# A change to a kernel

A Trainium2 kernel in raw Bass. Each change is traced through the code before it is run; then its result is given, and at the end why.

## The inputs

From the reference program:

~~~python
kernel_name = 'mk_hybrid_d1_jaxref_r8_a42d21'
~~~

The reference program's inputs, by name, type and shape:

~~~text
L0_attn_a_u: float32 [16, 256, 128]
L0_attn_a_W_in: float32 [548, 128]
L0_attn_a_conv_w: float32 [288, 1, 4]
L0_attn_a_conv_b: float32 [288]
L0_attn_a_dt_bias: float32 [4]
L0_attn_a_A_log: float32 [4]
L0_attn_a_D: float32 [4]
L0_attn_a_norm_w: float32 [256]
L0_attn_a_W_out: float32 [128, 256]
L0_attn_b_Win: float32 [512, 128]
L0_attn_b_A_log: float32 [256, 16]
L0_attn_b_WB: float32 [16, 128]
L0_attn_b_WC: float32 [16, 128]
L0_attn_b_Wdt: float32 [256, 128]
L0_attn_b_bdt: float32 [256]
L0_attn_b_dt_bias: float32 [256]
L0_attn_b_gamma: float32 [256]
L0_attn_b_beta: float32 [256]
L0_attn_b_Wout: float32 [128, 256]
L0_ffn_wqkv: float32 [2, 128, 1536]
L0_ffn_q_scale: float32 [2, 64]
L0_ffn_k_scale: float32 [2, 64]
L0_ffn_wo: float32 [2, 512, 128]
L0_ffn_ln_g: float32 [2, 128]
L0_ffn_ln_b: float32 [2, 128]
L0_ffn_w1: float32 [2, 128, 682]
L0_ffn_b1: float32 [2, 682]
L0_ffn_w2: float32 [2, 341, 128]
L0_ffn_b2: float32 [2, 128]
~~~

## The kernel

This version passes the check below. Parts that the changes do not touch are left out, as marked.

~~~python
import numpy as np
import concourse.bass as bass
from concourse import mybir
from contextlib import ExitStack
D, SEQ, BATCH = 128, 256, 16
NT = 2 * SEQ
PAIRS = BATCH // 2
NTOK = BATCH * SEQ
HEADS, DH, WINDOW, DEPTH = 8, 64, 64, 2
INNER = HEADS * DH
HID = 341
HID_TILES = [(0, 128), (128, 128), (256, HID - 256)]
# ... lines 13 to 23 left out
    at, out = 0, {}
# ... lines 25 to 28 left out
FIRST, N_FIRST = layout([
# ... lines 30 to 32 left out
LAYER = [("wqkv", 3 * INNER), ("wo", 4 * 128), ("w1", 2 * HID), ("w2", 3 * 128),
         ("b1", 6), ("b2", 1), ("lg", 1), ("lb", 1), ("qks", 4 * DH)]
# ... lines 35 to 39 left out
BF, N_BF = layout([("ident16", 128), ("band", 256), ("causal", 384), ("sel", 32 * 128)])
def program(nc, x_in, first_in, rest_in, bf_in, out):
# ... lines 42 to 44 left out
    with ctx:
        def sb(name, shape, dt=f32):
            return ctx.enter_context(nc.sbuf_tensor(name, shape, dt))
        def sem(name):
            return ctx.enter_context(nc.semaphore(name))
        X = sb("X", [128, NTOK])
        first = sb("first", [128, N_FIRST])
        rest = sb("rest", [128, N_REST])
        tabs16 = sb("tabs16", [128, N_BF], bf16)
        def F(name, a=0, b=None, p=128):
            at, n = FIRST[name]
            return first[0:p, at + a:at + (n if b is None else b)]
        def W(name, a=0, b=None, p0=0, p=128):
            at, n = REST[name]
            return rest[p0:p, at + a:at + (n if b is None else b)]
        def T16(name, a=0, b=None, p=128):
            at, n = BF[name]
            return tabs16[0:p, at + a:at + (n if b is None else b)]
# ... lines 63 to 76 left out
        psum = ctx.enter_context(nc.psum_tensor("psum", [128, 8, 512], f32))
        bank = [psum[:, k, :] for k in range(8)]
        STAT = bank[7]
        CEN = sb("CEN", [128, NT])
        LSQ = sb("LSQ", [128, NT])
        LLOG = LRS = LSQ
        LRS2 = sb("LRS2", [128, NT])
        CEN2 = sb("CEN2", [128, NT])
        LSQ2 = sb("LSQ2", [128, NT])
# ... lines 86 to 99 left out
        dt_bias_b = sb("dt_bias_b", [128, 2])
        out_bias_b = sb("out_bias_b", [128, 1])
        tab = sb("tab", [128, DEPTH, 2, 4, DH])
# ... lines 103 to 108 stand in the diff
        pre_ps = sem("pre_ps")
        pre_b = sem("pre_b")
        ZS = shared("ssd", [128, 2, NT])
        Y = shared("ssd", [128, 2, NT])
        YS = shared("ssd", [128, 2, NT])
        used["mamba"] = used["ssd"]
        ZA = [ZS, shared("ssd", [128, 2, NT])]
        XA = [shared("ssd", [128, 2, NT]) for _ in range(2)]
        BA = [shared("ssd", [NS, NT]) for _ in range(2)]
        CA = [shared("ssd", [NS, NT]) for _ in range(2)]
        sp = sb("sp", [128, 8, 16])
        adt = sb("adt", [128, 2, 16])
        SEG_BANK, Y_BANK, CB_BANK, X_BANK = (bank[0], bank[1]), (bank[2], bank[3]), bank[4], (bank[6], bank[5])
        win_bc = shared("ssd", [128, 48])
        BCT = shared("ssd", [48, 2, SEQ])
        CBM = shared("ssd", [128, 2, 384])
        XN = shared("ssd", [128, 2, SEQ + CONV - 1])
# ... lines 126 to 157 left out
        R = shared("layers", [128, NTOK])
        QKT = [shared("layers", [128, 8, NT]) for _ in range(2)]
        VT = [shared("layers", [128, 6, INNER]) for _ in range(2)]
        OT = [shared("layers", [128, 4, NT]) for _ in range(2)]
        HA = [sb(f"HA{k}", [128, NT]) for k in range(2)]
        HF = sb("HF", [128, NT])
        HN = sb("HN", [128, NT])
# ... lines 165 to 175 left out
        GE = shared("layers", [128, 3, NT])
        S_BANK, P_BANK, O_BANK = (bank[0], bank[1]), bank[2], bank[0][:, 256:512]
# ... lines 178 to 198 left out
        f_h = sem("f_h")
        f_pj = sem("f_pj")
# ... lines 201 to 210 left out
        f_vp = sem("f_vp")
        f_v = sem("f_v")
        f_vm = (sem("f_vm0"), sem("f_vm1"))
        class Norm:
            def __init__(self, tag):
                (self.ready, self.mean, self.cen, self.sq, self.var, self.log, self.rs, self.out) = (
                    sem(f"{tag}_{x}") for x in ("ready", "mean", "cen", "sq", "var", "log", "rs", "out"))
        inner, outer = Norm("fi"), Norm("fo")
# ... lines 219 to 271 left out
        m_g = sem("m_g")
# ... lines 273 to 284 left out
        class Slot:
            def __init__(self, eng, ph, i, j, last=None):
                self.eng, self.ph, self.i, self.j = eng, ph, i, j
                last = j if last is None else last
                self.looped = not isinstance(i, int)
                self.post = 1 <= j and last <= SLOTS
                self.pre = -1 <= j and last <= SLOTS - 2
                self.ahead = last + 2 < SLOTS
                self.outer = last + 2 < PAIRS
                self.last = last
            def has(self, m):
                return 0 <= self.j + m and self.last + m < SLOTS
            def side(self, m=0):
                return (self.j + m) % 2
            def layer(self, m):
                assert (self.j + m) // PAIRS == (self.last + m) // PAIRS
                return (self.j + m) // PAIRS
            def tokens(self, m):
                at = (self.j + m) % PAIRS * NT
                return bass.ds(self.i * (2 * NT) + at, NT) if self.looped else slice(at, at + NT)
            def wait_ge(self, semaphore, per, n, slot=0):
                self.count(semaphore, 2 * per, per * (SLOTS * self.ph + self.j + slot) + n)
            def wait_pair(self, semaphore, slot):
                self.count(semaphore, 2, PAIRS * self.ph + (self.j + slot) % PAIRS + 1)
            def count(self, semaphore, per_turn, const):
                if not self.looped:
                    if const > 0:
                        self.eng.wait_ge(semaphore, const)
                else:
                    assert const > 0
                    self.eng.wait_ge(semaphore, self.i * per_turn + const)
            def heads(self, g):
                m, g = g // 8, g % 8
                return (m, g) if self.has(m) else None
        def passes(eng, ph, slot):
            for n in (-1, 0, 1):
                slot(Slot(eng, ph, 0, n))
            with eng.Fori(0, 2) as i:
                for j in (2, 3):
                    slot(Slot(eng, ph, i, j, j + 2))
            for n in range(6, PAIRS + 1):
                slot(Slot(eng, ph, 0, n))
            with eng.Fori(0, PAIRS // 2 - 2) as i:
                for j in (PAIRS + 1, PAIRS + 2):
                    slot(Slot(eng, ph, i, j, j + PAIRS - 6))
            for n in range(SLOTS - 3, SLOTS + 1):
                slot(Slot(eng, ph, 0, n))
        class Turn:
            def __init__(self, eng, i, j):
# ... lines 334 to 339 left out
                self.final = j == PAIRS - 1
                self.stat = CLOSE if j == PAIRS else STAT
            def wait_ge(self, semaphore, per, n, pair=0):
                const = per * (self.j + pair) + n
                if self.looped:
                    assert const > 0
                    self.eng.wait_ge(semaphore, self.i * (2 * per) + const)
                elif const > 0:
                    self.eng.wait_ge(semaphore, const)
            def tokens(self, m):
                at = (self.j + m) * NT
                return bass.ds(self.i * (2 * NT) + at, NT) if self.looped else slice(at, at + NT)
# ... lines 352 to 367 left out
        def item(k, h, behind):
            h -= behind + FIRST_ITEM
            m, h = (1, h) if h >= 0 else (0, h + 8 * SPACING)
            exists = k.pre if m else k.has(0)
            return (m, h // SPACING) if exists and h % SPACING == 0 else None
# ... lines 373 to 380 stand in the diff
                k.wait_ge(f_v, 4, 2 * b + 2, slot=1)
                sp_.dma_start(v[0:64, 4 + b, :], v[64:128, 2 * b, :]).then_inc(f_vm[b], 16)
                sp_.dma_start(v[64:128, 4 + b, :], v[0:64, 2 * b + 1, :]).then_inc(f_vm[b], 16)
            def sp_slot(k):
# ... lines 385 to 387 left out
                if k.ph and k.post and k.layer(-1) == DEPTH - 1:
                    k.wait_pair(f_x, -1)
                    sp_.dma_start(out[:, k.tokens(-1)], X[:, k.tokens(-1)]).then_inc(out_done, 16)
            for ph in range(2):
                passes(sp_, ph, sp_slot)
# ... lines 393 to 399 stand in the diff
                if t.ahead:
                    t.wait_ge(ln_cen, 1, 1, pair=2)
                    nc.gpsimd.tensor_tensor(LSQ[:, :], CEN[:, :], CEN[:, :], ALU.mult).then_inc(ln_sq, 1)
            def decays(t):
                t.wait_ge(a_adt, 1, 1)
                for q in range(8):
                    b, h = divmod(q, SSD_HEADS)
                    t.wait_ge(a_seg, 8, q - 1)
                    a = adt[:, t.j % 2, :].rearrange("p (b t h) -> p b t h", b=2, t=2)[:, b, :, h:h + 1]
                    nc.gpsimd.tensor_tensor(AM[:, q % 2, 0:2, :], F("strict").rearrange("p (t s) -> p t s", t=2),
# ... lines 410 to 417 stand in the diff
            def scaled(k, m, n):
                k.wait_ge(f_rope, 8, n + 1, slot=m)
                k.wait_ge(f_sr, 8, n + 1, slot=m)
# ... lines 421 to 429 left out
            def square_centred(wait, norm, centred, square):
                wait(norm.cen)
                nc.gpsimd.tensor_tensor(square, centred, centred, ALU.mult).then_inc(norm.sq, 1)
            def pool_slot(k):
# ... lines 434 to 437 left out
                for g in range(8):
                    if item(k, 4 * g, 2):
                        rotated(k, *item(k, 4 * g, 2))
                    if k.heads(g + 1):
                        proportions(k, *k.heads(g + 1))
                    if item(k, 4 * g, 2):
                        scaled(k, *item(k, 4 * g, 2))
                    if k.outer and g == 0:
                        square_centred(outer_at, outer, CEN2[:, :], LSQ2[:, :])
                    if k.post and g == 2:
# ... lines 448 to 456 stand in the diff
            def odd_times_c(t, s):
                k = 2 * s + 1
                t.wait_ge(m_cs, NS, s + 1)
# ... lines 460 to 469 left out
            def pool_turn(t):
                for k in range(STEPS):
                    if t.states:
                        if k >= 2:
                            weighted_input(t, k)
# ... lines 475 to 481 stand in the diff
                        t.wait_ge(m_ln, 1, 1, pair=1)
                        t.wait_ge(m_lost, 1, 1, pair=1)
# ... lines 484 to 499 left out
            pool.wait_ge(m_g, 2 * PAIRS)
            layers_pool(1)
# ... lines 502 to 508 stand in the diff
                seg = SEG_BANK[q % 2]
                t.wait_ge(a_am, 8, q + 1)
# ... lines 511 to 515 left out
            def c_times_b(t, b):
# ... lines 517 to 519 left out
                mm(CB_BANK[:, 0:256], ba[:, SEQ * b:SEQ * b + 128], ca[:, SEQ * b:SEQ * b + SEQ], start=True, stop=True)
                mm(CB_BANK[:, 256:384], ba[:, SEQ * b + 128:SEQ * b + SEQ], ca[:, SEQ * b + 128:SEQ * b + SEQ],
                   start=True, stop=True).then_inc(a_cb, 1)
            def heads_out(t, p):
                b, h = divmod(2 * p, SSD_HEADS)
# ... lines 525 to 528 left out
                both = [(Y_BANK[h // 2][64 * r:64 * r + 64, SEQ * b:SEQ * b + SEQ],
# ... lines 530 to 533 left out
                    mm(y[:, 128:256], xh[:, 2 * b + 1, :], m[:, 256:384], start=False, stop=True).then_inc(a_y, 1)
            def a_pe_norm(t, h):
                if h == 11:
# ... lines 537 to 542 stand in the diff
                    mm(STAT, F("mean128"), LSQ[:, :], start=True, stop=True).then_inc(ln_var, 1)
            def a_pe_beginning(t, h):
                if h == 2:
                    t.wait_ge(ln_out, 1, 1, pair=1)
                    t.wait_ge(a_xt, 4, 4)
                    for tt in range(4):
                        b, tile = divmod(tt, 2)
                        last = mm(X_BANK[1][:, 4 * tt:4 * tt + 4], XN[:, b, 3 + 128 * tile:131 + 128 * tile],
                                  F("a_win", 544, 548), start=True, stop=True)
                    last.then_inc(a_dt, 1)
                    mm(X_BANK[0], F("a_win", 256, 384), XN[:, :, 3:3 + SEQ], start=True, stop=True).then_inc(a_z, 1)
                elif h == 4:
                    t.wait_ge(a_spd, 2, 1, pair=1)
                    mm(X_BANK[1], F("a_win", 384, 512), XN[:, :, 3:3 + SEQ], start=True, stop=True).then_inc(a_z, 1)
                elif h == 8:
                    t.wait_ge(a_cx, 8, 4, pair=1)
                    mm(X_BANK[0][0:48, :], win_bc[:, :], XN[:, :, 3:3 + SEQ], start=True, stop=True).then_inc(a_z, 1)
                    t.wait_ge(a_cx, 8, 8, pair=1)
                    mm(X_BANK[1], F("a_win", 0, 128), XN[:, :, 3:3 + SEQ], start=True, stop=True).then_inc(a_z, 1)
                elif h == 11:
                    t.wait_ge(a_cv, 4, 4, pair=1)
                    mm(X_BANK[0], F("a_win", 128, 256), XN[:, :, 3:3 + SEQ], start=True, stop=True).then_inc(a_z, 1)
                elif h in (14, 15):
                    part = h - 14
                    t.wait_ge(a_act, 6, 5 + part, pair=1)
                    for tt in (2 * part, 2 * part + 1):
                        for k in range(2):
                            at = 256 * (tt % 2) + 128 * k
                            last = nc.tensor.transpose(X_BANK[1 - part][:, at:at + 128],
                                                       XA[(t.j + 1) % 2][:, k, 128 * tt:128 * tt + 128], F("ident"))
                    last.then_inc(a_xtp, 1)
            def a_pe_ending(t, h):
                if h in (4, 5):
# ... lines 576 to 579 left out
                    last = mm(t.stat, F("mean256"), YS[:, half, :], start=half == 0, stop=half == 1)
                    if half:
                        last.then_inc(a_ms, 1)
                elif h in (8, 9):
# ... lines 584 to 586 left out
                    last = mm(t.stat, F("a_wout", 128 * half, 128 * half + 128), Y[:, half, :], start=half == 0, stop=half == 1)
                    if half:
                        last.then_inc(a_out, 1)
            def a_pe_turn(t):
                for h in range(16):
# ... lines 592 to 605 left out
                    if t.final:
# ... lines 607 to 611 left out
            def wait_scores(k, m, g):
                b, j = divmod(g, 4)
# ... lines 614 to 616 left out
            def scores(k, m, g):
                b, j = divmod(g, 4)
                q, key = QKT[k.side(m)][:, j, :], QKT[k.side(m)][:, 4 + j, :]
                halves = [(S_BANK[r], slice(64 * r, 64 * r + 64)) for r in range(2)]
                first_key = SEQ * b
                for tile in range(2):
                    cols = slice(128 * tile, 128 * tile + 128)
                    for window in range(2):
                        at = first_key + 128 * tile + 64 * window
                        seen = first_key + (64 + 64 * window if tile else 0)
                        for s, rows in halves:
                            last = mm(s[64 * window:64 * window + 64, cols], q[rows, at:at + 64], key[rows, seen:seen + 128],
                                      start=True, stop=True)
                            if tile and window:
                                last.then_inc(f_sim, 1)
            def flip(k, m, g):
                k.wait_ge(f_rp, 8, g + 1, slot=m)
                k.wait_ge(f_pta, 8, g, slot=m)
                for r in range(2):
                    for tile in range(2):
                        at = 256 * r + 128 * tile
                        last = nc.tensor.transpose(P_BANK[:, at:at + 128],
                                                   P[:, 2 * (g % 2) + r, 128 * tile:128 * tile + 128], F("ident"))
                last.then_inc(f_ptp, 1)
            def weigh(k, m, g, following):
# ... lines 642 to 653 left out
                for r, (o, head, pt) in enumerate(halves):
                    if r and following:
                        wait_scores(k, *following)
                    last = mm(o[:, 192:256], v[:, 2 * b + 1, head], pt[:, 192:256], start=True, stop=True)
                last.then_inc(f_pv, 1)
            def out_projection(k, half):
                l = k.layer(-1)
                if half == 0:
                    k.wait_ge(f_oe, 8, 8, slot=-1)
                    if k.outer:
                        k.wait_pair(outer.log, 2)
                for j in (2 * half, 2 * half + 1):
                    last = mm(STAT, W(f"wo{l}", 128 * j, 128 * j + 128), OT[k.side(-1)][:, j, :], start=j == 0, stop=j == 3)
                if half:
                    last.then_inc(f_at, 1)
# ... lines 669 to 671 left out
            def inner_var(k):
                k.wait_ge(inner.sq, 1, 1, slot=-1)
                mm(STAT, F("mean128"), LSQ[:, :], start=True, stop=True).then_inc(inner.var, 1)
            def hidden(k, half, m, done):
                at, size = HID_TILES[m]
                mm(HID_BANK[half][m][0:size, :], W(f"w1{k.layer(-1)}", half * HID + at, half * HID + at + size), HN[:, :],
# ... lines 678 to 696 left out
            def down_projection(k, m):
                size = HID_TILES[m][1]
                k.wait_ge(f_ga, 3, max(m, 1) + 1, slot=-1)
                last = mm(STAT, W(f"w2{k.layer(-1)}", 128 * m, 128 * m + 128, p=size), GE[0:size, m, :],
                          start=m == 0, stop=m == 2)
                if m == 2:
                    last.then_inc(f_ff, 1)
            def outer_mean(k, stat=STAT):
                if k.j > -2:
                    k.wait_pair(outer.log, 1)
                k.wait_ge(f_r2, 1, 1, slot=-2)
                mm(stat, F("mean128"), X[:, k.tokens(2)], start=True, stop=True).then_inc(outer.mean, 1)
            def outer_var(k, stat=STAT):
                k.wait_pair(outer.sq, 2)
                mm(stat, F("mean128"), LSQ2[:, :], start=True, stop=True).then_inc(outer.var, 1)
            def project(k, m, n):
                tt, part = divmod(n, 2)
                if n == 0:
                    k.wait_ge(f_h, 1, 1, slot=m)
                k.wait_ge(f_prod, 8, n - 1, slot=m)
                mm(QK_BANK[n % 2], HA[k.side(m)][:, 128 * tt:128 * tt + 128],
                   W(f"wqkv{k.layer(m)}", INNER * part, INNER * part + INNER), start=True, stop=True).then_inc(f_pj, 1)
            def project_v(k, tt):
                k.wait_ge(f_h, 1, 1, slot=1)
# ... lines 721 to 726 left out
                mm(V_BANK, HA[k.side(1)][:, 128 * tt:128 * tt + 128], W(f"wqkv{k.layer(1)}", 2 * INNER, 3 * INNER),
                   start=True, stop=True).then_inc(f_vp, 1)
            def to_features(k, m, n):
                part = n % 2
                k.wait_ge(f_qk, 8, n + 1, slot=m)
                k.wait_ge(f_qkt, 8, n, slot=m)
                for c in range(4):
# ... lines 734 to 755 stand in the diff
                                  start=k == 0, stop=k == 1)
                    last.then_inc(pre_ps, 1)
            def pe_closing(k, h):
                if k.ph:
# ... lines 760 to 766 left out
            def pe_dense(k, h):
                if k.j == -1:
                    pe_closing(k, h)
                if item(k, h, -1):
                    project(k, *item(k, h, -1))
                if k.outer and h == 1:
                    outer_mean(k)
                if k.outer and h == 4:
                    outer_var(k)
                if k.post:
# ... lines 777 to 788 left out
                    elif h == 25:
                        other_half(k, 1)
                        other_half(k, 2)
# ... lines 792 to 799 stand in the diff
                for g in range(8):
                    if k.heads(g - 1):
                        if k.heads(g + 1):
# ... lines 803 to 806 left out
                    if k.j == -1 and g == 6:
                        pe.wait_ge(m_x if k.ph else a_x, PAIRS)
# ... lines 809 to 814 left out
            def layers_pe(ph):
                passes(pe, ph, pe_slot)
# ... lines 817 to 821 left out
            def spread(t, column, dst, done, pair):
                mm(dst, T16("sel", 128 * column, 128 * column + 128, p=96), BS[(t.j + pair) % 2][:, :],
# ... lines 824 to 832 left out
            def half_sum(stat, k, weight, source, done):
                last = mm(stat, weight(k), source[:, k, :], start=k == 0, stop=k == 1)
                if k:
                    last.then_inc(done, 1)
            def pe_ending(t, k):
                if k in (1, 2):
                    t.wait_ge(m_g, 2, k, pair=-1)
# ... lines 840 to 844 left out
                elif k in (13, 14):
# ... lines 846 to 849 left out
                    half_sum(t.stat, k - 13, lambda half: W("b_wout", 128 * half, 128 * half + 128), Y, m_out)
            def pe_beginning(t, k):
                if k == 1:
                    t.wait_ge(m_zs, 2, 2)
                    mm(SIDE, F("mean128"), X[:, t.tokens(1)], start=True, stop=True).then_inc(ln_mean, 1)
# ... lines 855 to 857 left out
                elif k in (9, 10):
# ... lines 859 to 863 left out
                    mm((SIDE, STAT)[half], W("b_wdt", 128 * half, 128 * half + 128), HN[:, :],
                       start=True, stop=True).then_inc(m_vp, 1)
                elif k in (13, 15):
# ... lines 867 to 872 left out
                    mm(SIDE, W("b_win", 128 * half, 128 * half + 128), HN[:, :], start=True, stop=True).then_inc(m_xp, 1)
                elif k == 17:
                    t.wait_ge(m_xi, 2, 2, pair=1)
                    mm(SIDE[0:32, :], W("b_wbc"), HN[:, :], start=True, stop=True).then_inc(m_bp, 1)
                elif k in (20, 23):
                    half = (k - 20) // 3
                    t.wait_ge(m_zs if half else m_bd, 2, 1, pair=1)
                    mm(SIDE, W("b_win", 256 + 128 * half, 384 + 128 * half), HN[:, :], start=True, stop=True).then_inc(m_zp, 1)
            def accumulate(t, k):
                t.wait_ge(m_pco if k % 2 else m_pce, NS, k // 2 + 1)
                if k < 2:
                    t.wait_ge(m_g, 2, k + 1, pair=-1)
# ... lines 885 to 887 left out
            def pe_turn(t):
                if t.states:
                    spread_c(t, 1)
                for k in range(STEPS):
# ... lines 892 to 900 left out
                    if t.final and k == 1:
                        t.wait_ge(m_zs, 2, 2)
                        outer_mean(Slot(pe, 1, 0, -2), SIDE)
                    if t.final and k == 7:
                        outer_var(Slot(pe, 1, 0, -2), SIDE)
# ... lines 906 to 908 left out
                    spread_b(t, 0, pair=1)
                    spread_c(t, 0, pair=1)
                    spread_b(t, 1, pair=1)
# ... lines 912 to 917 stand in the diff
        @block.scalar
        def _(act):
# ... lines 920 to 926 stand in the diff
                if h == 2:
                    for half in range(2):
                        t.wait_ge(a_yg, 2, half + 1, pair=-1)
                        A(YS[:, half, :], Y[:, half, :], ACT.Square).then_inc(a_ysq, 1)
# ... lines 931 to 941 left out
            def a_act_beginning(t, h):
                side = (t.j + 1) % 2
# ... lines 944 to 951 left out
                elif h == 12:
                    for k in range(2):
                        t.wait_ge(a_cx, 8, 4 * k + 4, pair=1)
                        A(XA[side][:, k, :], XA[side][:, k, :], ACT.Silu, bias=F("a_convb", k, k + 1)).then_inc(a_act, 1)
                    for k, dst in enumerate((BA, CA)):
                        t.wait_ge(a_cv, 4, 4, pair=1)
                        rows = slice(32 * k, 32 * k + NS)
                        A(dst[side][:, :], BCT[rows, :, :].rearrange("p b t -> p (b t)"), ACT.Silu,
                          bias=F("a_convb_bc")[rows, :]).then_inc(a_act, 1)
                    for k in range(2):
                        t.wait_ge(a_z, 5, k + 4, pair=1)
                        A(ZA[side][:, k, :], X_BANK[1 - k], ACT.Silu).then_inc(a_act, 1)
                    nc.scalar.preload_act_table_set(EXP_LN)
            def a_act_turn(t):
                for h in range(16):
# ... lines 967 to 971 left out
                    if t.before:
                        a_act_ending(t, h)
                    if t.after:
# ... lines 975 to 981 stand in the diff
                k.wait_ge(f_nb, 16, 2 * g + r + 1, slot=m)
                A(p[:, 0:128], p[:, 0:128], ACT.Exp, bias=NB[:, s, r, 0:1], scale=-1.0, accum_out=LS[:, s, r, 0:1])
                A(p[:, 128:256], p[:, 128:256], ACT.Exp, bias=NB[:, s, r, 1:2], scale=-1.0,
                  accum_out=LS[:, s, r, 1:2]).then_inc(f_exp, 1)
            def flipped(k, m, g):
                k.wait_ge(f_pv, 8, g - 1, slot=m)
                k.wait_ge(f_ptp, 8, g + 1, slot=m)
                A(PT[:, g % 2, :], P_BANK, ACT.Copy).then_inc(f_pta, 1)
            def inverse_root(norm, wait, variance, root):
# ... lines 991 to 993 left out
                A(root, root, ACT.Exp, scale=-0.5).then_inc(norm.rs, 1)
            def gelus(k):
                for m, (at, size) in enumerate(HID_TILES):
                    k.wait_ge(f_g, 3, m + 1, slot=-1)
                    A(GE[0:size, m, :], HID_BANK[1][m][0:size, :], ACT.Gelu,
                      bias=b1f[0:size, k.layer(-1), 3 + m:4 + m]).then_inc(f_ge, 1)
                nc.scalar.preload_act_table_set(EXP_LN)
            def squares(k, m, n):
                k.wait_ge(f_pj, 8, n + 1, slot=m)
                k.wait_ge(f_rope, 8, n - 1, slot=m)
                A(SQN[:, n % 2, :], QK_BANK[n % 2], ACT.Square).then_inc(f_sq, 1)
            def values(k, tt):
                k.wait_ge(f_vp, 4, tt + 1, slot=1)
                A(VT[k.side(1)][:, tt, :], V_BANK, ACT.Copy).then_inc(f_v, 1)
# ... lines 1008 to 1012 left out
            def features(k, m, n):
                tt, part = divmod(n, 2)
                k.wait_ge(f_xp, 8, n + 1, slot=m)
                A(QKT[k.side(m)][:, 4 * part:4 * part + 4, 128 * tt:128 * tt + 128],
                  T_BANK.rearrange("p (c t) -> p c t", t=128), ACT.Copy).then_inc(f_qkt, 1)
# ... lines 1018 to 1023 stand in the diff
                    if h in at:
                        act_ending(Turn(act, 0, PAIRS), at[h])
# ... lines 1026 to 1029 left out
            def act_dense(k, h):
# ... lines 1031 to 1036 left out
                if k.outer and h == 5:
                    inverse_root(outer, outer_at, STAT, LSQ2[:, :])
                if k.post and h == 14:
                    inverse_root(inner, inner_at, STAT, LSQ[:, :])
                if item(k, h, 0):
                    squares(k, *item(k, h, 0))
                if item(k, h, 7):
                    features(k, *item(k, h, 7))
                if item(k, h, 3):
                    norms(k, *item(k, h, 3))
# ... lines 1047 to 1061 left out
            def layers_act(ph):
                nc.scalar.preload_act_table_set(EXP_LN)
                passes(act, ph, act_slot)
# ... lines 1065 to 1070 left out
            def act_ending(t, k):
                if k == 7:
                    for half in range(2):
                        t.wait_ge(m_cen, 2, half + 1, pair=-1)
                        A(YS[:, half, :], Y[:, half, :], ACT.Square).then_inc(m_sq, 1)
# ... lines 1076 to 1080 left out
            def act_beginning(t, k):
                if k == 5:
                    t.wait_ge(ln_cen, 1, LN_M + 1, pair=1)
                    A(LSQ[:, :], CEN[:, :], ACT.Square).then_inc(ln_sq, 1)
# ... lines 1085 to 1101 left out
                elif k in (17, 19):
                    half = (k - 17) // 2
                    t.wait_ge(m_xp, 2, half + 1, pair=1)
                    A(XI[:, half, :], SIDE, ACT.Copy).then_inc(m_xi, 1)
                elif k == 21:
# ... lines 1107 to 1109 left out
                    A(BS[(t.j + 1) % 2][0:32, :], SIDE[0:32, :], ACT.Copy).then_inc(m_bs, 1)
                elif k in (23, 25):
                    part = (k - 21) // 2
                    t.wait_ge(m_bd, 2, part, pair=1)
                    A(BS[(t.j + 1) % 2][32 * part:32 * part + 32, :], BR[32 * part:32 * part + 32, :],
                      ACT.Copy).then_inc(m_bs, 1)
# ... lines 1116 to 1124 left out
            def copy_c(t, s):
                t.wait_ge(m_bc, NS, s + 1)
                t.wait_ge(m_pco, NS, s - 1)
                A(CS[:, s % 2, :], C_BANK[s % 2], ACT.Copy).then_inc(m_cs, 1)
            def act_turn(t):
                for k in range(STEPS):
# ... lines 1131 to 1147 left out
                    if t.after:
                        act_beginning(t, k)
                    if t.final and k == 10:
# ... lines 1151 to 1156 stand in the diff
            act.wait_ge(m_g, 2 * PAIRS)
            layers_act(1)
        @block.vector
        def _(dve):
            v = nc.vector
            TT, TS, STT = v.tensor_tensor, v.tensor_scalar, v.scalar_tensor_tensor
            v.memset(eps_col[:, :], EPS)
            v.memset(unscale_col[:, :], LN_UNSCALE)
            v.memset(XN[:, :, 0:CONV - 1], 0.0)
            v.memset(HA[0][:, :], 0.0)
# ... lines 1167 to 1173 stand in the diff
            TS(win_bc[:, 32:48], F("a_win", 528, 544), 1.0, None, ALU.mult)
            for k in range(2):
                last = TS(F("a_wout", 128 * k, 128 * k + 128), F("a_wout", 128 * k, 128 * k + 128),
                          F("a_normw", k, k + 1), None, ALU.mult)
            last.then_inc(pre_a, 1)
            dve.wait_ge(in_x, 16)
            dve.wait_ge(pre_a, 1)
            def a_dve_ending(t, h):
# ... lines 1182 to 1194 left out
                elif h == 10:
                    xs = X[:, t.tokens(-1)]
                    t.wait_ge(a_out, 1, 1, pair=-1)
                    TT(xs, xs, t.stat, ALU.add).then_inc(a_x, 1)
            def conv_bc(t, taps):
                src = pair(X_BANK[0][0:48, :])
                for i in taps:
                    t.wait_ge(a_cv, 4, i, pair=1)
                    if i == 0:
                        t.wait_ge(a_act, 6, 4)
                        t.wait_ge(a_z, 5, 3, pair=1)
                        TS(BCT[:, :, :], src, F("a_convc", 3, 4, p=48), None, ALU.mult).then_inc(a_cv, 1)
                    else:
                        STT(BCT[:, :, i:], src[:, :, 0:SEQ - i], F("a_convc", 3 - i, 4 - i, p=48), BCT[:, :, i:],
                            ALU.mult, ALU.add).then_inc(a_cv, 1)
            def conv_x(t, k, taps):
                src, dst = pair(X_BANK[k]), pair(XA[(t.j + 1) % 2][:, k, :])
                for i in taps:
                    if i == 0:
                        t.wait_ge(a_z, 5, k + 1, pair=1)
                        TS(dst, src, F("a_convw", 4 * k + 3, 4 * k + 4), None, ALU.mult).then_inc(a_cx, 1)
                    else:
                        t.wait_ge(a_cx, 8, 4 * k + i, pair=1)
                        STT(dst[:, :, i:], src[:, :, 0:SEQ - i], F("a_convw", 4 * k + 3 - i, 4 * k + 4 - i), dst[:, :, i:],
                            ALU.mult, ALU.add).then_inc(a_cx, 1)
# ... lines 1220 to 1229 stand in the diff
                    t.wait_ge(a_xtp, 2, tt // 2 + 1)
                    at = 256 * (tt % 2)
                    TT(XT[t.j % 2][:, tt, :].rearrange("p (h d) -> p h d", h=SSD_HEADS),
                       X_BANK[1 - tt // 2][:, at:at + 256].rearrange("p (h d) -> p h d", h=SSD_HEADS),
                       sp[:, 7, 4 * tt:4 * tt + 4].unsqueeze(2).to_broadcast([128, SSD_HEADS, DH]), ALU.mult).then_inc(a_xt, 1)
            def a_dve_beginning(t, h):
                side = (t.j + 1) % 2
# ... lines 1237 to 1241 left out
                elif h == 3:
                    t.wait_ge(a_dt, 1, 1, pair=1)
                    TT(sp[:, 0, :], X_BANK[1][:, 0:16], F("a_dtb"), ALU.add).then_inc(a_spd, 1)
# ... lines 1245 to 1253 left out
                elif h == 7:
# ... lines 1255 to 1262 left out
                    STT(adt[:, side, :], sp[:, 7, :], -1.0, a_exp[:, :], ALU.mult, ALU.mult).then_inc(a_adt, 1)
# ... lines 1264 to 1267 left out
            def a_dve_turn(t):
                for h in range(16):
# ... lines 1270 to 1287 left out
                    if t.final:
                        a_dve_final(t, h)
            def shifted(src, dst, done):
                TS(dst[0:64, :], src[0:64, :], 1.0, None, ALU.mult)
                TS(dst[64:128, :].rearrange("p (b t) -> p b t", b=2)[:, :, 1:],
                   src[64:128, :].rearrange("p (b t) -> p b t", b=2)[:, :, 0:SEQ - 1], 1.0, None, ALU.mult).then_inc(done, 1)
# ... lines 1294 to 1307 left out
            def output(k, m, g):
                b, j = divmod(g, 4)
# ... lines 1310 to 1313 left out
                v.tensor_copy(OT[k.side(m)][:, j, SEQ * b:SEQ * b + SEQ], O_BANK[:, 0:256]).then_inc(f_oe, 1)
# ... lines 1315 to 1318 left out
            def after_attention(k):
                r = R[:, k.tokens(-1)]
# ... lines 1321 to 1324 left out
            def centre(norm, wait, src, mean, dst):
                wait(norm.mean)
                TT(dst, src, mean, ALU.subtract).then_inc(norm.cen, 1)
            def normalise(norm, wait, centred, root, dst):
                wait(norm.rs)
                wait(norm.cen)
                TT(dst, centred, root, ALU.mult).then_inc(norm.out, 1)
            def gated(k, m):
                size = HID_TILES[m][1]
                k.wait_ge(f_a, 3, m + 1, slot=-1)
                STT(GE[0:size, m, :], HID_BANK[0][m][0:size, :], b1f[0:size, k.layer(-1), m:m + 1],
                    GE[0:size, m, :], ALU.add, ALU.mult).then_inc(f_ga, 1)
            def after_feed_forward(k):
                r = R[:, k.tokens(-1)]
                k.wait_ge(f_ff, 1, 1, slot=-1)
                STT(r, STAT, W(f"b2{k.layer(-1)}"), r, ALU.add, ALU.add).then_inc(f_r2, 1)
                if k.layer(-1) == DEPTH - 1:
                    k.wait_ge(f_r2, 1, 1, slot=-1)
                    xs = X[:, k.tokens(-1)]
                    TT(xs, xs, r, ALU.add).then_inc(f_x, 1)
            def shift_ahead(k):
                if k.layer(2):
                    k.wait_ge(f_r2, 1, 1, slot=2 - PAIRS)
                else:
                    k.wait_pair(outer.out, 2)
                k.wait_ge(f_pj, 8, 8)
                k.wait_ge(f_vp, 4, 4)
                shifted(R[:, k.tokens(2)], HA[k.side(2)], f_h)
# ... lines 1353 to 1363 stand in the diff
                        c = 3 * g + m
                        TT(b1f[0:size, l, c:c + 1], X_BANK[1][0:size, 8 * l + c:8 * l + c + 1],
                           W(f"b1{l}", c, c + 1, p=size), ALU.add)
                TS(W(f"w1{l}"), W(f"w1{l}"), W(f"lg{l}"), None, ALU.mult)
            def layer_tables(l):
                for t in range(2):
                    TT(tab[:, l, t, :, :].rearrange("p a d -> p (a d)"), W("rotary", 4 * DH * t, 4 * DH * t + 4 * DH),
                       W(f"qks{l}"), ALU.mult)
            def scan_weights():
                v.tensor_copy(out_bias_b[:, :], X_BANK[1][:, 16:17])
                for k in range(2):
                    TS(W("b_wout", 128 * k, 128 * k + 128), W("b_wout", 128 * k, 128 * k + 128), W("b_gamma", k, k + 1),
                       None, ALU.mult)
            def scan_biases():
                TT(dt_bias_b[:, :], W("b_bdt"), W("b_dtb"), ALU.add)
# ... lines 1379 to 1398 stand in the diff
                tt, part = divmod(n, 2)
                k.wait_ge(f_sq, 8, n + 1, slot=m)
                k.wait_ge(f_xp, 8, n - 1, slot=m)
# ... lines 1402 to 1407 left out
                for r in range(2):
                    sin = t[:, 2 + part, 32 * r:32 * r + 32].unsqueeze(1).to_broadcast([128, HEADS, 32])
                    last = TT(y[:, :, r, :], x[:, :, 1 - r, :], sin, ALU.mult)
                last.then_inc(f_prod, 1)
            def sums(k, m, n):
                k.wait_ge(f_sq, 8, n + 1, slot=m)
                k.wait_ge(f_sl, 8, n - 1, slot=m)
                v.reduce_sum(SM[:, n % 2, :], SQN[:, n % 2, :].rearrange("p (h d) -> p h d", d=DH), AX.X).then_inc(f_sm, 1)
# ... lines 1416 to 1418 left out
            def dve_closing(k, h):
                if k.ph:
# ... lines 1421 to 1427 left out
            def dve_dense(k, h):
# ... lines 1429 to 1434 left out
                if k.ahead and h == 19:
                    shift_ahead(k)
                if k.outer and h == 2:
                    centre(outer, outer_at, X[:, k.tokens(2)], STAT, CEN2[:, :])
                if k.outer and h == 7:
                    normalise(outer, outer_at, CEN2[:, :], LSQ2[:, :], R[:, k.tokens(2)])
# ... lines 1441 to 1454 left out
                if item(k, h, 2):
                    sums(k, *item(k, h, 2))
                    products(k, *item(k, h, 2))
# ... lines 1458 to 1475 left out
            def layers_dve(ph):
                passes(dve, ph, dve_slot)
# ... lines 1478 to 1500 left out
            def dve_ending(t, k):
                if k in (0, 1):
                    t.wait_ge(m_acc, STEPS, STEPS - 1 + k, pair=-1)
                    t.wait_ge(m_zs, 2, k + 1, pair=-1)
                    TT(Y[:, k, :], ZM[(t.j - 1) % 2][:, k, :], ACC_BANK[k], ALU.mult).then_inc(m_g, 1)
                elif k in (3, 4):
                    half = k - 3
                    t.wait_ge(m_mean, 1, 1, pair=-1)
                    t.wait_ge(m_g, 2, half + 1, pair=-1)
# ... lines 1510 to 1515 left out
                elif k == 16:
                    xs = X[:, t.tokens(-1)]
                    t.wait_ge(m_out, 1, 1, pair=-1)
                    STT(xs, t.stat, out_bias_b[:, :], xs, ALU.add, ALU.add).then_inc(m_x, 1)
            def dve_beginning(t, k):
                if k == 3:
                    t.wait_ge(ln_mean, 1, LN_M + 1, pair=1)
                    TT(CEN[:, :], X[:, t.tokens(1)], SIDE, ALU.subtract).then_inc(ln_cen, 1)
# ... lines 1524 to 1556 left out
            def dve_turn(t):
                if t.states:
                    times_b(t, 0)
                for k in range(STEPS):
# ... lines 1561 to 1566 left out
                    if t.before:
                        dve_ending(t, k)
                    if t.after:
# ... lines 1570 to 1577 stand in the diff
            dve.wait_ge(m_g, 2 * PAIRS)
            layers_dve(1)
def shape_tables():
# ... lines 1581 to 1586 left out
    t = np.arange(SEQ, dtype=np.float32)
    freqs = (t[:, None] * inv_freq[None, :]).astype(np.float32).astype(np.float64)
    base = (half.astype(np.float64) + 0.4 * DH) / (1.4 * DH)
    scale = base[None, :] ** ((t.astype(np.float64) - SEQ // 2) / (WINDOW // 2))[:, None]
# ... lines 1591 to 1614 left out
    for name, (at, n) in sizes.items():
# ... lines 1616 to 1618 left out
def kernel(**inputs):
# ... lines 1620 to 1625 left out
    A = {k[10:]: a for k, a in g.items() if k.startswith("L0_attn_a_")}
# ... lines 1627 to 1637 left out
    for l in range(DEPTH):
        b1 = np.zeros((2, 3 * 128), np.float32)
        b1[:, :HID] = L["b1"][l].reshape(2, HID)
        w2 = np.zeros((3 * 128, D), np.float32)
        w2[:HID] = L["w2"][l]
        qs, ks = L["q_scale"][l], L["k_scale"][l]
        r.update({
            f"wqkv{l}": L["wqkv"][l], f"wo{l}": cols(L["wo"][l], 4),
            f"w1{l}": L["w1"][l], f"w2{l}": cols(w2, 3), f"b1{l}": b1.reshape(6, 128).T, f"b2{l}": L["b2"][l][:, None],
            f"lg{l}": L["ln_g"][l][:, None], f"lb{l}": L["ln_b"][l][:, None],
# ... lines 1648 to 1652 left out
    arrays = {"x": x, "first": pack(FIRST, N_FIRST, f, np.float32), "rest": pack(REST, N_REST, r, np.float32),
              "tabs16": pack(BF, N_BF, b, ml_dtypes.bfloat16)}
# ... lines 1655 to 1661 left out
~~~

## The check

Each version is built for the chip and then run in the instruction-level simulator with its race detector on. The run must end, and the outputs must be finite and agree with the reference within bounds. A version can fail by a data race, a semaphore race, a deadlock, NaN or inf, wrong values, a read of memory that it has not written, or a refusal by the build. The simulator fills memory that was never written with NaN and refuses most reads of bytes that still belong to an earlier tile.

## Change 1, to the kernel above

~~~diff
--- before.py
+++ after.py
@@ -103,6 +103,8 @@
         b1f = sb("b1f", [128, DEPTH, 6])
         in_first = sem("in_first")
         in_x = sem("in_x")
+        in_tabs = sem("in_tabs")
+        in_xs = sem("in_xs")
         in_rest = sem("in_rest")
         pre_a = sem("pre_a")
         pre_aexp = sem("pre_aexp")
@@ -373,8 +375,9 @@
         @block.sync
         def _(sp_):
             sp_.dma_start(first[:, :], first_in).then_inc(in_first, 16)
-            sp_.dma_start(X[:, :], x_in).then_inc(in_x, 16)
-            sp_.dma_start(tabs16[:, :], bf_in).then_inc(in_first, 16)
+            sp_.dma_start(X[:, 0:2 * NT], x_in[:, 0:2 * NT]).then_inc(in_x, 16)
+            sp_.dma_start(tabs16[:, :], bf_in).then_inc(in_tabs, 16)
+            sp_.dma_start(X[:, 2 * NT:], x_in[:, 2 * NT:]).then_inc(in_xs, 16)
             sp_.dma_start(rest[:, :], rest_in).then_inc(in_rest, 16)
             def mixed_values(k, b):
                 v = VT[k.side(1)]
@@ -393,7 +396,7 @@
             sp_.wait_ge(out_done, 16 * PAIRS)
         @block.gpsimd
         def _(pool):
-            pool.wait_ge(in_first, 32)
+            pool.wait_ge(in_first, 16)
             def pool_heads(t):
                 if t.states:
                     decays(t)
@@ -410,8 +413,6 @@
                                             a.to_broadcast([128, 2, 128]), ALU.mult)
                     nc.gpsimd.tensor_tensor(AM[:, q % 2, 2, :], F("ones"), a[:, 1, :].to_broadcast([128, 128]),
                                             ALU.mult).then_inc(a_am, 1)
-                    if t.final and q == 3:
-                        square_first(0)
             def rotated(k, m, n):
                 k.wait_ge(f_prod, 8, n + 1, slot=m)
                 nc.gpsimd.tensor_tensor(CQ[:, n % 2, :], CQ[:, n % 2, :], SQN[:, n % 2, :], ALU.add).then_inc(f_rope, 1)
@@ -448,9 +449,14 @@
                         square_centred(inner_at, inner, CEN[:, :], LSQ[:, :])
             def layers_pool(ph):
                 passes(pool, ph, pool_slot)
-            def square_first(ph):
-                first = Slot(pool, ph, 0, -2)
+            def square_first():
+                first = Slot(pool, 1, 0, -2)
                 square_centred(lambda semaphore: first.wait_pair(semaphore, 2), outer, CEN2[:, :], LSQ2[:, :])
+            def normalise_first(t):
+                first = Slot(pool, 1, 0, -2)
+                t.wait_ge(m_g, 2, 2, pair=-1)
+                first.wait_pair(outer.rs, 2)
+                nc.gpsimd.tensor_tensor(R[:, first.tokens(2)], CEN2[:, :], LSQ2[:, :], ALU.mult).then_inc(outer.out, 1)
             staged(pool, pool_heads)
             pool.wait_ge(a_yd, 2 * PAIRS)
             layers_pool(0)
@@ -475,7 +481,9 @@
                         if k % 2 == 0 and k >= 4:
                             odd_times_c(t, k // 2 - 2)
                     if t.final and k == 5:
-                        square_first(1)
+                        square_first()
+                    if t.final and k == 13:
+                        normalise_first(t)
                     if not t.after:
                         continue
                     if k == 16:
@@ -502,7 +510,7 @@
         @block.tensor
         def _(pe):
             mm = nc.tensor.matmul
-            pe.wait_ge(in_first, 32)
+            pe.wait_ge(in_first, 16)
             pe.wait_ge(pre_a, 1)
             pe.wait_ge(in_x, 16)
             def segsum(t, q):
@@ -537,6 +545,8 @@
                     t.wait_ge(ln_log, 1, 1, pair=1)
                     if t.before:
                         t.wait_ge(a_x, 1, 1, pair=-1)
+                    if t.j == 0:
+                        pe.wait_ge(in_xs, 16)
                     mm(STAT, F("mean128"), X[:, t.tokens(2)], start=True, stop=True).then_inc(ln_mean, 1)
                 elif h == 14:
                     t.wait_ge(ln_sq, 1, 1, pair=2)
@@ -734,22 +744,23 @@
                     last = nc.tensor.transpose(T_BANK[:, 128 * c:128 * c + 128],
                                                CQ[:, part, 128 * c:128 * c + 128], F("ident"))
                 last.then_inc(f_xp, 1)
-            def small_sums(l):
-                for g in range(2):
-                    for m, (at, size) in enumerate(HID_TILES):
-                        mm(X_BANK[1][0:size, 8 * l + 3 * g + m:8 * l + 3 * g + m + 1],
-                           W(f"w1{l}", HID * g + at, HID * g + at + size), W(f"lb{l}"), start=True, stop=True)
+            def small_sums(l, g):
+                for m, (at, size) in enumerate(HID_TILES):
+                    last = mm(X_BANK[1][0:size, 8 * l + 3 * g + m:8 * l + 3 * g + m + 1],
+                              W(f"w1{l}", HID * g + at, HID * g + at + size), W(f"lb{l}"), start=True, stop=True)
+                if g:
+                    last.then_inc(pre_ps, 1)
             def a_pe_final(t, h):
                 first = Slot(pe, 0, 0, -2)
                 if h == 2:
                     t.wait_ge(a_xt, 4, 4)
                     pe.wait_ge(a_x, 1)
                     outer_mean(first, X_BANK[0])
-                elif h in (6, 10):
+                elif h == 6:
+                    outer_var(first, X_BANK[0])
+                elif h in (3, 5, 7, 9):
                     pe.wait_ge(in_rest, 16)
-                    small_sums((h - 6) // 4)
-                elif h == 8:
-                    outer_var(first, X_BANK[0])
+                    small_sums(*divmod((h - 3) // 2, 2))
                 elif h == 11:
                     for k in range(2):
                         last = mm(X_BANK[1][:, 16:17], W("b_wout", 128 * k, 128 * k + 128), W("b_beta", k, k + 1),
@@ -792,8 +803,8 @@
                     elif h == 29:
                         for m in range(3):
                             down_projection(k, m)
-                if item(k, h, 7):
-                    to_features(k, *item(k, h, 7))
+                if item(k, h, 6):
+                    to_features(k, *item(k, h, 6))
                 if k.pre and h in (3, 7, 13, 29):
                     project_v(k, (3, 7, 13, 29).index(h))
             def pe_slot(k):
@@ -912,6 +923,7 @@
                 if t.states:
                     for k in range(STEPS - 3, STEPS):
                         accumulate(t, k)
+            pe.wait_ge(in_tabs, 16)
             pairs(pe, pe_turn)
             pe.wait_ge(m_g, 2 * PAIRS)
             layers_pe(1)
@@ -920,7 +932,7 @@
             A = nc.scalar.activation
             EXP_LN = "natural_log_exp_and_others"
             nc.scalar.preload_act_table_set(EXP_LN)
-            act.wait_ge(in_first, 32)
+            act.wait_ge(in_first, 16)
             A(a_exp[:, :], F("a_alog"), ACT.Exp).then_inc(pre_aexp, 1)
             act.wait_ge(pre_a, 1)
             def a_act_ending(t, h):
@@ -975,7 +987,11 @@
                         a_act_beginning(t, h)
                     if t.ahead:
                         a_act_norm(t, h)
-                    if t.final and h == 10:
+                    if t.final and h == 5:
+                        first = Slot(act, 0, 0, -2)
+                        first.wait_pair(outer.cen, 2)
+                        A(LSQ2[:, :], CEN2[:, :], ACT.Square).then_inc(outer.sq, 1)
+                    if t.final and h == 7:
                         root_first(0, X_BANK[0])
             def exponentials(k, m, g, r):
                 p, s = P[:, 2 * (g % 2) + r, :], g % 2
@@ -1018,6 +1034,15 @@
             def root_first(ph, variance):
                 first = Slot(act, ph, 0, -2)
                 inverse_root(outer, lambda semaphore: first.wait_pair(semaphore, 2), variance, LSQ2[:, :])
+            def shift_first():
+                first = Slot(act, 1, 0, -2)
+                first.wait_pair(outer.out, 2)
+                first.wait_ge(f_pj, 8, 8)
+                first.wait_ge(f_vp, 4, 4)
+                src, dst = R[:, first.tokens(2)], HA[first.side(2)]
+                A(dst[0:64, :], src[0:64, :], ACT.Copy)
+                A(dst[64:128, :].rearrange("p (b t) -> p b t", b=2)[:, :, 1:],
+                  src[64:128, :].rearrange("p (b t) -> p b t", b=2)[:, :, 0:SEQ - 1], ACT.Copy).then_inc(f_h, 1)
             def act_closing(k, h):
                 if k.ph:
                     at = {5: 7, 9: 10}
@@ -1151,6 +1176,8 @@
                         root_first(1, SIDE)
                     if k == 10:
                         nc.scalar.preload_act_table_set(SIG_TANH)
+                    if t.final and k == 18:
+                        shift_first()
                 if t.states:
                     copy_c(t, NS - 1)
             pairs(act, act_turn)
@@ -1167,7 +1194,7 @@
             v.memset(HA[1][:, :], 0.0)
             v.memset(HF[:, :], 0.0)
             v.memset(P[:, :, :], 0.0)
-            dve.wait_ge(in_first, 32)
+            dve.wait_ge(in_first, 16)
             dve.wait_ge(pre_aexp, 1)
             TS(win_bc[:, 0:16], F("a_win", 512, 528), 1.0, None, ALU.mult)
             v.memset(win_bc[:, 16:32], 0.0)
@@ -1220,10 +1247,14 @@
             def masked(t, b):
                 t.wait_ge(a_cb, 2, b + 1)
                 t.wait_ge(a_mm, 8, 4 * b + 4, pair=-1)
+                if t.j == 0 and b == 0:
+                    dve.wait_ge(in_tabs, 16)
                 TT(CBM[:, b, :], CB_BANK[:, 0:384], T16("causal"), ALU.mult).then_inc(a_cm, 1)
             def a_dve_norm(t, h):
                 if h == 12:
                     t.wait_ge(ln_mean, 1, 1, pair=2)
+                    if t.j == 0:
+                        dve.wait_ge(in_xs, 16)
                     TT(CEN[:, :], X[:, t.tokens(2)], STAT, ALU.subtract).then_inc(ln_cen, 1)
             def x_times_dt(t):
                 for tt in range(4):
@@ -1353,11 +1384,10 @@
             def centre_first(ph, mean):
                 first = Slot(dve, ph, 0, -2)
                 centre(outer, lambda semaphore: first.wait_pair(semaphore, 2), X[:, first.tokens(2)], mean, CEN2[:, :])
-            def normalise_first(ph):
-                first = Slot(dve, ph, 0, -2)
+            def normalise_first():
+                first = Slot(dve, 0, 0, -2)
                 normalise(outer, lambda semaphore: first.wait_pair(semaphore, 2), CEN2[:, :], LSQ2[:, :],
                           R[:, first.tokens(2)])
-                shift_ahead(first)
             def layer_weights(l):
                 for g in range(2):
                     for m, (at, size) in enumerate(HID_TILES):
@@ -1379,20 +1409,24 @@
                 TS(sg_bias[:, :], W("b_alog"), -1.0, float(np.log(2.0)), ALU.mult, ALU.add)
                 TS(th_bias[:, :], W("b_alog"), -0.5, float(0.5 * np.log(2.0)), ALU.mult, ALU.add).then_inc(pre_b, 1)
             def a_dve_final(t, h):
-                if h == 3:
+                if h == 0:
                     dve.wait_ge(in_rest, 16)
                     layer_tables(0)
-                elif h == 4:
+                elif h == 1:
+                    layer_tables(1)
+                elif h == 3:
                     centre_first(0, X_BANK[0])
-                elif h == 5:
-                    layer_tables(1)
-                elif h == 12:
-                    normalise_first(0)
-                elif h == 13:
+                elif h == 7:
                     dve.wait_ge(pre_ps, 1)
                     layer_weights(0)
-                elif h == 15:
+                elif h == 9:
+                    normalise_first()
+                    shift_ahead(Slot(dve, 0, 0, -2))
+                elif h == 11:
+                    dve.wait_ge(pre_ps, 2)
                     layer_weights(1)
+                elif h == 13:
+                    dve.wait_ge(pre_ps, 3)
                     scan_weights()
                     scan_biases()
             def products(k, m, n):
@@ -1570,8 +1604,6 @@
                         dve_beginning(t, k)
                     if t.final and k == 3:
                         centre_first(1, SIDE)
-                    if t.final and k == 13:
-                        normalise_first(1)
             pairs(dve, dve_turn)
             for k in (0, 1):
                 dve_ending(Turn(dve, 0, PAIRS), k)
~~~

### Trace

1. The diff in order.
- New semaphores in_tabs, in_xs. X arrives as columns 0:1024 (in_x) and 1024: (in_xs); tabs16 moves to in_tabs. First-engine waits on in_first drop from 32 to 16.
- Pool: square_first for phase 0 is gone. Phase 1 keeps it and gains normalise_first at k=13 (reads CEN2, LSQ2; writes R; waits m_g, outer.rs).
- PE: in_xs wait at t.j == 0. small_sums is split over h=3,5,7,9 (bank 5). outer_var moves from h=8 to 6. to_features moves from offset 7 to 6. in_tabs wait before pairs.
- ACT: phase-0 square at h=5, root at h=7; shift_first at final k=18 (reads R, writes HA[0], increments f_h).
- DVE: in_tabs in masked, in_xs in a_dve_norm, a reordered a_dve_final with pre_ps at 1, 2, 3; its phase-1 normalise is removed.

2. Split X load. in_x covers pairs 0 and 1 (2*NT = 1024 columns). Reads use `X[:, t.tokens(2)]`: turn -2 reads 0:512, turn -1 reads 512:1024, turn 0 reads 1024:1536. Both PE and DVE wait `in_xs, 16` at t.j == 0, before that read. Later turns follow on those queues. Other X reads (tokens(-1), mamba, the output DMA) come after these engines passed the wait. Each DMA has its own semaphore, so no increment can fill another's count.

3. tabs16. Printed first use in phase 0 is `T16("causal")` in masked, guarded at j=0, b=0, the first call. "sel" is used by spread on PE, after `pe.wait_ge(in_tabs, 16)`. "band" users are in left-out lines; layer work follows the first passage through SSD, which needs a_cm from DVE. Nothing printed reads it sooner.

4. Phase-0 first norm chain. PE h=2 waits a_xt 4,4 and a_x, then writes bank 6 with the mean. DVE h=3 centres; ACT h=5 waits outer.cen 1 and squares into LSQ2; PE h=6 waits outer.sq 1 and writes bank 6; ACT h=7 takes log and root; DVE h=9 normalises. Can it cycle? a_xt comes from DVE x_times_dt, which must precede DVE h=3, because a_dve_beginning h=3 in ordinary turns waits a_dt, which PE issues only after a_xt. Each later link goes to a larger h on another engine. PE h=6 to ACT h=7 has one position of slack; PE feeds ACT in the SSD part. The exact per-h waits of that loop are left out, and no printed line closes a cycle.

5. R aliasing in phase 0. R heads "layers" and ZS heads "ssd"; if those regions share bytes, R[:, 0:512] is ZS[:, 0], thus ZA[0]. Turn 7's ending handles pair 6, ZA[0], and the ACT squares at h=2 wait on its a_yg. Pair 7 uses ZA[1]. The move from h=12 to 9 stays behind the last reader.

6. pre_ps. Calls are divmod((h-3)//2, 2): h=3 (0,0), h=5 (0,1), h=7 (1,0), h=9 (1,1). Increments occur for g=1: value 1 after h=5, 2 after h=9, 3 after h=11. DVE waits 1 at h=7, 2 at h=11, 3 at h=13. layer_weights(0) rewrites w1_0 in place only after PE's reads of it; w1_1 likewise; b_wout is scaled after value 3. One engine increments, so no count is ambiguous.

7. Does DVE's read of bank 5 meet PE's writes? layer_weights(0) reads columns 0:6 while PE may write columns 8:14, and layer_weights(1) reads 8:14 while PE may write column 16. Bytes are disjoint, but bank and quadrants are the same, and nothing orders them. The Trainium skill's PSUM page calls this pairing a PSUM_COLLISION on silicon. Whether the check counts it needs a comparison: O_BANK is bank[0] columns 256:512 and S_BANK[0] columns of bank 0. weigh calls wait_scores before its last matmul, so the following scores appear to write bank 0 while output reads O_BANK after f_pv, with no place for a wait on that read. The lines that call them are left out, but this suggests that the passing version already has disjoint-column overlap in one bank. The suspicion is not closed; it stays the largest risk.

8. Phase 1 normalise on Pool. At final j=7, `t.wait_ge(m_g, 2, 2, pair=-1)` is 2*6+2 = 14, so pair 6's product with ZM[0] is done before R overwrites bytes that may belong to it. outer.rs target is 8+0+1 = 9, after cen and sq. Pool can reach k=13 with ACT inputs earlier than ACT's k=18, so ACT's wait on outer.out 9 does not cycle.

9. shift_first. f_pj target is 8*(16-2)+8 = 120 and f_vp 4*14+4 = 60, both reached in phase 0, covering HA[0]'s last user, slot 14. ACT Copy is legal SBUF to SBUF and, as a filler function, lies in every table set. Two activations on one FIFO, increment on the last. Column 0 of the upper halves stays zero from the memset.

10. With DVE no longer doing the normalise, what stops DVE slot -1 from overwriting CEN2 during Pool's read? centre waits outer.mean 10, from PE outer_mean at h=1. Rotations at h=4g with offset 2 imply SPACING 4 and FIRST_ITEM 2, if the items fill 32 positions. Then project n=0 falls at h=1, before outer_mean in pe_dense, and waits f_h 17, which ACT gives only after outer.out 9. So CEN2, LSQ2, f_h and outer.out increments are all ordered through that chain.

11. to_features at offset 6: n runs at h=8+4n, n=6 wrapping to h=0 of the next slot, n=7 to h=4. Pool's scaled(n) sits at h=4+4n, one group earlier, and features on ACT at h=9+4n. At h=8 PE needs f_qk 1; Pool needs proportions of head 2, whose scores PE issued in group 0. T_BANK reuse is guarded by `f_qkt, 8, n`. project_v's hidden waits may concern bank sharing and cannot be seen.

12. Weighing: printed orderings hold for loads, pre_ps counts, the moved norm and the shift. The riskiest new access is DVE reading bank 5 during PE writes to other columns, supported only by the similar bank 0 overlap. The riskiest byte reuse, CEN2 in phase 1, closes by project's `k.wait_ge(f_h, 1, 1, slot=m)`. The forecast is a pass, with a bank conflict as the chief alternative.

Verdict before the run: it passes the check (chance of passing: 70 in 100).

### Result

The version failed with a data race.

~~~text
PsumBankConflict: PSUM bank conflict (core 0): DVE READ(psum) and the earlier PE WRITE(psum) both use PSUM bank 5, partitions 0-31, and nothing orders them: the earlier instruction is PE instruction #581 and engine DVE is only synchronized with PE instructions through #569.
Prior Instruction I-3866 :  PE Matmult out=[dt.float32@psum_set+2570:[[4096, 85], [1, 1]]] in=[dt.float32@rest_set+7013:[[8366, 128], [1, 1]], dt.float32@rest_set+6195:[[8366, 128], [1, 85]]] start_tensor_calc=True stop_tensor_calc=True tile_size=(128, 128) tile_position=(0, 0) 
Current Instruction I-19841 : DVE TensorTensor wait:S[pre_ps]>=1 out=[dt.float32@b1f_set:[[12, 128], [1, 1]]] in=[dt.float32@psum_set+2560:[[4096, 128], [1, 1]], dt.float32@rest_set+3626:[[8366, 128], [1, 1]]] op=AluOpType.add 
~~~

## Trying a fix

Step 7 found it: PE #581, `small_sums(1, 0)` at offset 2570, against DVE's `layer_weights(0)` read at 2560 behind `pre_ps` 1. Layer 1 behind 2 meets the `h == 11` write likewise. Every bank 5 read needs count 3, taken at `h == 13`, where that wait already stands.

~~~diff
--- before.py
+++ after.py
@@ -1417,15 +1417,11 @@
                 elif h == 3:
                     centre_first(0, X_BANK[0])
-                elif h == 7:
-                    dve.wait_ge(pre_ps, 1)
-                    layer_weights(0)
                 elif h == 9:
                     normalise_first()
                     shift_ahead(Slot(dve, 0, 0, -2))
-                elif h == 11:
-                    dve.wait_ge(pre_ps, 2)
-                    layer_weights(1)
                 elif h == 13:
                     dve.wait_ge(pre_ps, 3)
+                    layer_weights(0)
+                    layer_weights(1)
                     scan_weights()
                     scan_biases()
~~~

Count 3 comes from PE's last printed bank 5 write at `h == 11`, so both layers' sums and the bias are complete before any of these DVE reads. The wait stays at its old place, so no new cycle arises; the unpatched kernel read bank 5 there and later. The remaining risk is a second fault behind the first, chiefly the phase 1 normalise on Pool or `to_features` at offset 6 against left-out lines. A pass is more likely than not. Chance of passing: 70 in 100.

The patched version passed the check.

The run confirms that both layers' reads are ordered after the small sums and the bias sum at `h == 11`; the patched version was not run on a chip. The patch cures the fault but gives up reading at `h == 7` and `h == 11`. The order could instead be made by holding PE's later sums until DVE's reads are done. "Every bank 5 read" is too wide: `x_times_dt` reads there without `pre_ps`, and PE's wait on `a_xt` at `h == 2` keeps the small sums behind it. "there and later" fits the kernel before the change, not the failing version.

## Why change 1 failed

The rule comes from the message and the Trainium skill's PSUM page: two engines on one bank and quadrant need an order, even at different columns. Before the change, the only increment followed PE's last sums, so one wait covered them all. The page reports colliding reads mostly returning wrong data on trn2; a run on a chip would be at risk whenever the two overlap in time.

The trace in hindsight. Step 7 went wrong. It had the fault in hand: "Bytes are disjoint, but bank and quadrants are the same, and nothing orders them." It then discounted it because the passing version seemed to overlap in bank 0. That rested on an assumption that nothing orders `output`'s read of `O_BANK` against the next scores, though the lines that call `scores` and most of the body of `wait_scores` are not printed. The analogy was no evidence, and the printed code was enough.

Step 7's second pair is also a fault by the same rule. The failing run stopped before naming it, and the patched version lacks it. Step 6's counts are right, but they prove only that the bytes are ready, not that the bank is free. Step 12 kept the conflict merely as an alternative, yet it should have decided the forecast.

To carry over. When one completion count is split into stages so that a reader can start earlier, list every later access by another engine to the same PSUM bank and quadrant, and order each against the read. A stage count that covers only the columns read does not order the read against those accesses.
